# A change to a kernel

A Trainium2 kernel in Tile for eight cores. Each change is traced through the code before it is run; then its result is given, and at the end why.

## The inputs

From the reference program:

~~~python
kernel_name = 'mk_prb_d1_jaxref_r8_8b841f'
~~~

The reference program's inputs, by name, type and shape, before any split over the cores:

~~~text
L0_attn_x: bfloat16 [4, 1024, 128]
L0_attn_W_in: bfloat16 [128, 128]
L0_attn_Kx: bfloat16 [64, 1, 3]
L0_attn_Kz: bfloat16 [64, 1, 3]
L0_attn_W_xproj: bfloat16 [24, 64]
L0_attn_W_dt: bfloat16 [64, 8]
L0_attn_b_dt: bfloat16 [64]
L0_attn_A_log: bfloat16 [64, 8]
L0_attn_D: bfloat16 [64]
L0_attn_W_out: bfloat16 [128, 128]
L0_ffn_w12: bfloat16 [8, 512, 128]
L0_ffn_w3: bfloat16 [8, 128, 256]
L0_ffn_gate_w: bfloat16 [8, 128]
~~~

## The kernel

This version passes the check below.

~~~python
import ml_dtypes
import numpy as np
import concourse.bass as bass
from concourse import mybir
from concourse.libnrt import PhysicalAddress
from concourse.replica_groups import get_dma_mask_from_physical, logical_to_physical_core_id
A = mybir.ActivationFunctionType
OP = mybir.AluOpType
BF = mybir.dt.bfloat16
F32 = mybir.dt.float32
ALL = ("core_a", "core_b", "hbm")
LNEXP = "natural_log_exp_and_others"
SILU = "silu_and_others"
def input_shard_spec():
    return {
        "L0_attn_x": (("core_a", "core_b"), None, None),
        "L0_attn_W_dt": ("hbm", None),
        "L0_attn_b_dt": ("hbm",),
        "L0_attn_A_log": ("hbm", None),
        "L0_ffn_w12": (ALL, None, None),
        "L0_ffn_w3": (ALL, None, None),
    }
def _phys(arm, rank):
    return logical_to_physical_core_id(arm.logical - arm.logical % 8 + rank)
def _mask(arm, src, dst):
    return get_dma_mask_from_physical(_phys(arm, src), _phys(arm, dst))
def _consts():
    c = np.zeros((128, 128 + 64 + 256 + 256), np.float32)
    c[:, :128] = np.eye(128)
    for k in range(2):
        for p in range(128):
            c[p, 128 + 32 * k + 16 * k + p // 8] = -1.0
        for h in range(2):
            for ch in range(16):
                c[32 * h + 16 * k + ch, 192 + 128 * k + 8 * ch:192 + 128 * k + 8 * ch + 8] = 1.0
    c[:, 576:] = 1.0
    for h in range(2):
        for s in range(8):
            c[32 * h + s, 448 + s:576:8] = 1.0
    return c.astype(ml_dtypes.bfloat16)
ON_POOL = (3, 4, 5, 6, 7, 8, 9)
PRE = 4
POOL_GATES = (3, 4, 5, 6, 7)
def kernel(tc, ins, outs):
    nc = tc.nc
    E = mybir.EngineType
    x = ins["L0_attn_x"]
    out = outs[0]
    cscratch = nc.dram_tensor("cscratch", [64, 512], BF)
    cdram = nc.inline_tensor(_consts(), name="consts")
    with (
        tc.sbuf_pool(name="sb", bufs=1) as sb,
        tc.psum_pool(name="ps", bufs=1) as ps,
        tc.manual_schedule(engines={E.PE, E.Activation, E.DVE, E.Pool, E.SP}),
    ):
        def T(shape, dt, name):
            return sb.tile(shape, dt, name=name)
        def P(tag, shape, dt, name):
            return ps.tile(shape, dt, name=name, tag=tag, bufs={"m": 1, "h1": 2, "h2": 3, "po": 2}[tag])
        X = T([128, 4, 2, 128], BF, "X")
        Xo = T([128, 2, 2, 128], BF, "Xo")
        w12n = T([128, 2, 2, 128], BF, "w12n")
        w3n = T([128, 256], BF, "w3n")
        cst = T([128, 704], BF, "cst")
        win = T([128, 128], BF, "win")
        kk = T([128, 3], BF, "kk")
        wx0 = T([24, 64], BF, "wx0")
        al = T([128, 2], BF, "al")
        bdt = T([64, 1], BF, "bdt")
        wdtn = T([32, 8], BF, "wdtn")
        won = T([128, 128], BF, "won")
        dcb = T([128, 1], BF, "dcb")
        gwn = T([8, 128], BF, "gwn")
        ident = cst[:, :128]
        def xsrc(h):
            return x[0, 512 * h:512 * h + 512, :].rearrange("(b p j) d -> p b j d", p=128, j=2)
        nc.sync.dma_start(out=X[:, 0:2], in_=xsrc(0))
        nc.scalar.dma_start(out=X[:, 2:4], in_=xsrc(1))
        nc.sync.dma_start(out=w12n[:], in_=ins["L0_ffn_w12"][0].rearrange("(g p j) d -> p g j d", g=2, j=2))
        nc.scalar.dma_start(out=cst[:], in_=cdram[:])
        nc.sync.dma_start(out=w3n[:], in_=ins["L0_ffn_w3"][0])
        nc.scalar.dma_start(out=win[:], in_=ins["L0_attn_W_in"][:, :])
        nc.gpsimd.dma_start(out=kk[0:64, :], in_=ins["L0_attn_Kx"][:, 0, :])
        nc.gpsimd.dma_start(out=kk[64:128, :], in_=ins["L0_attn_Kz"][:, 0, :])
        nc.scalar.dma_start(out=wx0[:], in_=ins["L0_attn_W_xproj"][:, :])
        nc.gpsimd.dma_start(out=al[:], in_=ins["L0_attn_A_log"][:, :].flatten().rearrange("(k p) -> p k", k=2))
        nc.gpsimd.dma_start(out=gwn[:], in_=ins["L0_ffn_gate_w"][:, :])
        nc.gpsimd.dma_start(out=wdtn[:], in_=ins["L0_attn_W_dt"][:, :])
        pid = nc.partition_id(engines=[E.SP, E.DVE])
        half = pid % 2
        nc.sync.dma_start(
            out=Xo[:],
            in_=x[0, bass.ds(half * 512, 512), :].rearrange("(b p j) d -> p b j d", p=128, j=2),
        )
        nc.sync.dma_start(out=won[:], in_=ins["L0_attn_W_out"][:, :])
        nc.gpsimd.memset(dcb[:], 1.0)
        for h in range(2):
            nc.gpsimd.dma_start(out=bdt[32 * h:32 * h + 32, :], in_=ins["L0_attn_b_dt"][:].unsqueeze(1))
        nc.gpsimd.dma_start(out=dcb[0:64, :], in_=ins["L0_attn_D"][:].unsqueeze(1))
        nc.scalar.preload_act_table_set(LNEXP)
        eps = T([128, 1], F32, "eps")
        nc.vector.memset(eps[:], 1e-5)
        xnT = T([128, 1026], BF, "xnT")
        nc.vector.memset(xnT[:, 0:1], 0.0)
        nc.vector.memset(xnT[:, 1025:1026], 0.0)
        zeros = T([128, 512], BF, "zeros")
        nc.vector.memset(zeros[:], 0.0)
        def warm(dst, n):
            for _ in range(n):
                nc.tensor.matmul(dst, lhsT=zeros[:, :dst.shape[0]], rhs=zeros[:, :dst.shape[1]], start=True, stop=True,
                                 skip_group_check=True)
        wall = T([128, 8, 768], BF, "wall")
        ysend = T([32, 1024], BF, "ysend")
        yall = T([32, 2, 8, 512], BF, "yall")
        res = [T([128, 256], BF, f"res{b}") for b in range(2)]
        rall = [T([128, 8, 256], BF, f"rall{b}") for b in range(2)]
        with tc.collective(replica_groups=[list(range(8))],
                           shared_outs=[wall[:], yall[:], rall[0][:], rall[1][:]], sems=5) as cc:
            s_w, s_y0, s_y1, s_0, s_1 = cc.sems
            pwm = P("h2", [128, 512], F32, "pwm")
            warm(pwm[:], 5)
            pe1 = P("po", [128, 6, 128], BF, "pe1")
            for g in range(2):
                for j in range(2):
                    nc.tensor.transpose(pe1[:, 2 * g + j, :], w12n[:, g, j, :], ident)
            for j in range(2):
                nc.tensor.transpose(pe1[:, 4 + j, :], w3n[:, j::2], ident)
            warm(pwm[:], 2)
            st = T([128, 8, 6], F32, "st")
            rstd = T([128, 8], F32, "rstd")
            nb = T([128, 8], F32, "nb")
            m2 = T([128, 8], F32, "m2")
            d1 = T([128, 8], F32, "d1")
            q1 = T([128, 8], F32, "q1")
            lv = T([128, 8], F32, "lv")
            xn = T([128, 8, 128], BF, "xn")
            Xv = X[:].rearrange("p b j d -> p (b j) d")
            for i in range(8):
                nc.vector.bn_stats(st[:, i, :], Xv[:, i, :])
            nc.vector.tensor_tensor(d1[:], st[:, :, 1], st[:, :, 4], op=OP.subtract)
            nc.vector.tensor_tensor(q1[:], st[:, :, 2], st[:, :, 5], op=OP.add)
            nc.vector.tensor_tensor(d1[:], d1[:], d1[:], op=OP.mult)
            nc.vector.scalar_tensor_tensor(q1[:], d1[:], 32.0, q1[:], op0=OP.mult, op1=OP.add)
            nc.vector.tensor_tensor(m2[:], st[:, :, 1], st[:, :, 4], op=OP.add)
            a_abs = T([128, 2], F32, "a_abs")
            nc.scalar.activation(a_abs[:], al[:], A.Abs)
            a_e = T([128, 2], F32, "a_e")
            nc.scalar.activation(a_e[:], a_abs[:], A.Exp, scale=-1.0)
            a_l = T([128, 2], F32, "a_l")
            nc.scalar.activation(a_l[:], a_e[:], A.Ln, bias=1.0)
            nc.scalar.activation(lv[:], q1[:], A.Ln, scale=1.0 / 128, bias=eps[:])
            nc.scalar.activation(rstd[:], lv[:], A.Exp, scale=-0.5)
            wsend = T([128, 768], BF, "wsend")
            nc.scalar.activation(wsend[:], pe1[:].rearrange("p a b -> p (a b)"), A.Copy)
            inc = cc.remote_dma_broadcast_einops(wall[:], wsend[:], remote_sem=s_w, repeat="R p f -> S p R f")
            cc.wait_inc(s_w, inc, acquire=[wall[:]])
            nc.scalar.preload_act_table_set(SILU)
            wxr = T([24, 2, 2, 32], BF, "wxr")
            nc.vector.tensor_copy(wxr[:, :, 0, :], wx0[:, bass.ds(half * 32, 32)].unsqueeze(1).to_broadcast([24, 2, 32]))
            nc.vector.tensor_copy(wxr[:, :, 1, :], wx0[:, bass.ds(32 - half * 32, 32)].unsqueeze(1).to_broadcast([24, 2, 32]))
            pxw = P("m", [128, 24], BF, "pxw")
            nc.tensor.transpose(pxw[:], wxr[:].rearrange("r a b c -> r (a b c)"), cst[0:24, 0:24])
            pdt = P("h2", [8, 32], BF, "pdt")
            nc.tensor.transpose(pdt[:], wdtn[:], cst[0:32, 0:32])
            pgw = P("h2", [128, 8], BF, "pgw")
            nc.tensor.transpose(pgw[:], gwn[:], cst[0:8, 0:8])
            kf = T([128, 3], F32, "kf")
            nc.vector.tensor_copy(kf[:], kk[:])
            wk = T([128, 3, 128], BF, "wk")
            for k in range(3):
                nc.vector.tensor_scalar(wk[:, k, :], win[:], kf[:, k:k + 1], None, op0=OP.mult)
            nc.vector.scalar_tensor_tensor(nb[:], m2[:], -0.5, rstd[:], op0=OP.mult, op1=OP.mult)
            pw = P("po", [128, 3, 128], BF, "pw")
            for k in range(3):
                nc.tensor.transpose(pw[:, k, :], wk[:, k, :], ident)
            pr = P("h2", [128, 4, 128], BF, "pr")
            for i in range(4):
                nc.tensor.transpose(pr[:, i, :], Xo[:, i // 2, i % 2, :], ident)
            px = [P("h1", [128, 4, 128], BF, f"px{h}") for h in range(2)]
            wkR = T([128, 3, 64], BF, "wkR")
            wkT = T([128, 3, 128], BF, "wkT")
            def norm(eng, i):
                eng.tensor_scalar(xn[:, i, :], Xv[:, i, :], rstd[:, i:i + 1], nb[:, i:i + 1], op0=OP.mult, op1=OP.add)
            for i in (3, 7):
                norm(nc.gpsimd, i)
            for i in (0, 1, 2):
                norm(nc.vector, i)
            gwT = T([128, 8], BF, "gwT")
            nc.vector.tensor_copy(gwT[:], pgw[:])
            nc.vector.tensor_copy(wkR[:, :, 0:32], pw[:, :, bass.ds(half * 32, 32)])
            for i in (4, 5, 6):
                norm(nc.vector, i)
            nc.vector.tensor_copy(wkR[:, :, 32:64], pw[:, :, bass.ds(32 - half * 32, 32)])
            for i in range(8):
                nc.tensor.transpose(px[i // 4][:, i % 4, :], xn[:, i, :], ident)
            wdtT = T([8, 32], BF, "wdtT")
            nc.vector.tensor_copy(wdtT[:], pdt[:])
            wbc = T([128, 2, 16], BF, "wbc")
            nc.vector.tensor_copy(wbc[:], pxw[:, 8:24].unsqueeze(1).to_broadcast([128, 2, 16]))
            def xnT_out(h):
                return xnT[:, 1 + 512 * h:513 + 512 * h].rearrange("q (b p j) -> q b j p", b=2, j=2)
            nc.scalar.activation(xnT_out(0), px[0][:].rearrange("q (b j) p -> q b j p", b=2), A.Copy)
            xr = T([128, 4, 128], BF, "xr")
            nc.scalar.activation(xr[:], pr[:], A.Copy)
            nc.vector.tensor_copy(xnT_out(1), px[1][:].rearrange("q (b j) p -> q b j p", b=2))
            nc.scalar.activation(wkT[:], pw[:], A.Copy)
            bdf = T([64, 1], F32, "bdf")
            nc.gpsimd.tensor_copy(bdf[:], bdt[:])
            dcf = T([128, 1], F32, "dcf")
            nc.gpsimd.tensor_copy(dcf[:], dcb[:])
            pg = P("h2", [128, 5, 8], F32, "pg")
            nc.tensor.matmul(pg[:, 4, :], lhsT=cst[:, 576:704], rhs=gwT[:], start=True, stop=False, skip_group_check=True)
            pc = P("h1", [128, 512], F32, "pc")
            warm(pc[:], 3)
            for i in range(4):
                nc.tensor.matmul(pg[:, i, :], lhsT=xr[:, i, :], rhs=gwT[:], start=False, stop=(i == 3), skip_group_check=True)
            rsto = T([128, 4], F32, "rsto")
            nc.vector.tensor_copy(rsto[:], rstd[:, bass.ds(half * 4, 4)])
            mo = T([128, 4], F32, "mo")
            nc.vector.tensor_copy(mo[:], m2[:, bass.ds(half * 4, 4)])
            xnTo = T([128, 514], BF, "xnTo")
            nc.vector.tensor_copy(xnTo[:], xnT[:, bass.ds(half * 512, 514)])
            cor = T([128, 4, 8], F32, "cor")
            nc.vector.tensor_tensor(cor[:], pg[:, 4:5, :].to_broadcast([128, 4, 8]), mo[:].unsqueeze(2).to_broadcast([128, 4, 8]), op=OP.mult)
            sc = T([128, 4, 8], F32, "sc")
            nc.vector.scalar_tensor_tensor(sc[:], cor[:], -0.5, pg[:, 0:4, :], op0=OP.mult, op1=OP.add)
            top = T([128, 4, 8], F32, "top")
            for i in range(4):
                nc.vector.max(top[:, i, :], sc[:, i, :])
            mid = T([128, 4], F32, "mid")
            nc.vector.tensor_tensor(mid[:], top[:, :, 0], top[:, :, 1], op=OP.add)
            mk = T([128, 4, 8], F32, "mk")
            nc.vector.tensor_tensor(mk[:], sc[:], top[:, :, 1:2].to_broadcast([128, 4, 8]), op=OP.is_ge)
            th = T([128, 4, 8], F32, "th")
            nc.vector.scalar_tensor_tensor(th[:], mid[:].unsqueeze(2).to_broadcast([128, 4, 8]), -0.5, sc[:],
                                           op0=OP.mult, op1=OP.add)
            nc.vector.tensor_tensor(th[:], th[:], rsto[:].unsqueeze(2).to_broadcast([128, 4, 8]), op=OP.mult)
            for h in range(2):
                for k in range(3):
                    nc.tensor.matmul(pc[64 * h:64 * h + 64, :], lhsT=wkR[:, k, :], rhs=xnT[:, 512 * h + k:512 * h + k + 512],
                                     start=(k == 0), stop=(k == 2))
            xb = T([128, 512], BF, "xb")
            nc.scalar.activation(xb[:], pc[:], A.Silu)
            xe = T([128, 2, 1024], BF, "xe")
            for h in range(2):
                for k in range(2):
                    nc.sync.dma_start(
                        out=xe[:, k, 512 * h:512 * h + 512],
                        in_=xb[64 * h + 16 * k:64 * h + 16 * k + 16, :].unsqueeze(1).to_broadcast([16, 8, 512]))
            pmd = P("m", [128, 32], F32, "pmd")
            nc.tensor.matmul(pmd[:], lhsT=wxr[0:8].rearrange("r a b c -> r (a b c)"), rhs=wdtT[:], start=True, stop=True)
            wdt = T([128, 32], BF, "wdt")
            nc.vector.tensor_copy(wdt[:], pmd[:])
            nc.scalar.activation(th[:], th[:], A.Tanh)
            xF = T([128, 2, 2, 128], BF, "xF")
            nc.vector.tensor_copy(xF[:], xnTo[:, 1:513].rearrange("q (b p j) -> q b j p", b=2, j=2))
            gt = T([128, 4, 8], BF, "gt")
            nc.vector.scalar_tensor_tensor(gt[:], th[:], 1.0, mk[:], op0=OP.add, op1=OP.mult)
            pbc = P("po", [64, 512], F32, "pbc")
            warm(pbc[:], 2)
            for h in range(2):
                nc.tensor.matmul(pbc[32 * h:32 * h + 32, :], lhsT=wbc[64 * h:64 * h + 64].rearrange("q r n -> q (r n)"),
                                 rhs=xb[64 * h:64 * h + 64, :], start=True, stop=True)
            pgt = P("h1", [8, 4, 128], BF, "pgt")
            for i in range(4):
                nc.tensor.transpose(pgt[:, i, :], gt[:, i, :], ident)
            bct = T([64, 512], BF, "bct")
            nc.scalar.activation(bct[:], pbc[:], A.Tanh)
            nc.sync.dma_start(out=cscratch[:, :], in_=bct[:])
            gtT = T([8, 512], BF, "gtT")
            nc.vector.tensor_scalar(gtT[:], pgt[:].rearrange("e i p -> e (i p)"), 0.5, None, op0=OP.mult)
            gbc = T([128, 8, 512], BF, "gbc")
            for e in POOL_GATES:
                (nc.gpsimd if e < 6 else nc.sync).dma_start(out=gbc[:, e, :], in_=gtT[e:e + 1, :].unsqueeze(1).to_broadcast([1, 128, 512]))
            be = T([128, 1024], BF, "be")
            ce = T([128, 1024], BF, "ce")
            for n, dst in ((0, be), (8, ce)):
                for h in range(2):
                    nc.sync.dma_start(
                        out=dst[:, 512 * h:512 * h + 512],
                        in_=cscratch[32 * h + n:32 * h + n + 8, :].unsqueeze(0).to_broadcast([16, 8, 512]))
            xg = T([128, 8, 512], BF, "xg")
            xFf = xF[:].rearrange("q b j p -> q (b j p)")
            units = [(b, e) for b in range(2) for e in range(8)]
            hids, sl1s = {}, {}
            h1s, h2s = {}, {}
            def mm1(i, tag="h1"):
                b, e = units[i]
                h1s[i] = P(tag, [128, 2, 256], F32, "h1")
                for c in range(2):
                    nc.tensor.matmul(h1s[i][:, c, :], lhsT=wall[:, e, 128 * c:128 * c + 128],
                                     rhs=xF[:, b].rearrange("q j p -> q (j p)"), start=(c == 0), stop=(c == 1), skip_group_check=True)
            def mm2(i, fill=0):
                b, e = units[i]
                h2s[i] = P("h2", [128, 2, 256], F32, "h2")
                warm(h2s[i][:].rearrange("p c t -> p (c t)"), fill)
                for c in range(2):
                    nc.tensor.matmul(h2s[i][:, c, :], lhsT=wall[:, e, 256 + 128 * c:384 + 128 * c],
                                     rhs=xg[:, e, 256 * b:256 * b + 256], start=(c == 0), stop=(c == 1), skip_group_check=True)
            def silu(i):
                sl1s[i] = sb.tile([128, 2, 256], BF, name="sl1", tag="sl1", bufs=10)
                nc.scalar.activation(sl1s[i][:], h1s[i][:], A.Silu)
            def mult(i):
                hid = sb.tile([128, 2, 256], BF, name="hid", tag="hid", bufs=10)
                hids[i] = hid
                if i in ON_POOL:
                    h2c = sb.tile([128, 2, 256], BF, name="h2c", tag="h2c", bufs=6)
                    nc.scalar.activation(h2c[:], h2s[i][:], A.Copy)
                    nc.gpsimd.tensor_tensor(hid[:], h2c[:], sl1s[i][:], op=OP.mult)
                else:
                    nc.vector.tensor_tensor(hid[:], h2s[i][:], sl1s[i][:], op=OP.mult)
            def down(i):
                b, e = units[i]
                for j in range(2):
                    for c in range(2):
                        nc.tensor.matmul(po[b][:, j, :], lhsT=hids[i][:, c, 128 * j:128 * j + 128],
                                         rhs=wall[:, e, 512 + 128 * c:640 + 128 * c], start=False, stop=False, skip_group_check=True)
            def gate_psum(e):
                pgb = P("h2", [128, 512], F32, "pgb")
                nc.tensor.matmul(pgb[:], lhsT=cst[0:8, e:e + 1].to_broadcast([8, 128]), rhs=gtT[:], start=True, stop=True)
                nc.vector.tensor_tensor(xg[:, e, :], xFf, pgb[:], op=OP.mult)
            for i in range(2):
                mm1(i)
            mm1(2, "po")
            mm1(3, "m")
            for i in range(3):
                gate_psum(i)
            pd = P("po", [64, 512], F32, "pd")
            for h in range(2):
                nc.tensor.matmul(pd[32 * h:32 * h + 32, :], lhsT=wdt[64 * h:64 * h + 64, :], rhs=xb[64 * h:64 * h + 64, :],
                                 start=True, stop=True)
            for i in range(PRE):
                silu(i)
            for i in range(3):
                mm2(i)
            pwo = P("h1", [128, 128], BF, "pwo")
            nc.tensor.transpose(pwo[:], won[:], ident)
            pwy = P("m", [32, 2, 128], BF, "pwy")
            for h in range(2):
                nc.tensor.transpose(pwy[:, h, :], won[:, 32 * h:32 * h + 32], ident)
            nc.scalar.preload_act_table_set(LNEXP)
            na = T([128, 2], F32, "na")
            nc.vector.scalar_tensor_tensor(na[:], al[:], 0.0, a_l[:], op0=OP.max, op1=OP.add)
            nc.vector.tensor_scalar(na[:], na[:], 1e-4, -1.0, op0=OP.add, op1=OP.mult)
            q = T([128, 2, 1024], BF, "q")
            dec = T([128, 2, 1024], F32, "dec")
            u = T([128, 2, 1024], BF, "u")
            drv = T([128, 2, 1024], F32, "drv")
            ss = T([128, 2, 1024], BF, "ss")
            steps = [(0, 0), (1, 0), (0, 1), (1, 1)]
            et = T([64, 512], F32, "et")
            nc.scalar.activation(et[:], pd[:], A.Exp, bias=bdf[:])
            woD = T([128, 128], BF, "woD")
            nc.scalar.activation(woD[:], pwo[:], A.Copy, scale=dcf[:])
            woY = T([32, 2, 128], BF, "woY")
            nc.scalar.activation(woY[:], pwy[:], A.Copy)
            mult(0)
            mult(1)
            nc.vector.tensor_scalar(et[:], et[:], float(np.expm1(1e-4)), float(np.expm1(1.0)), op0=OP.max, op1=OP.min)
            delta = T([64, 512], BF, "delta")
            nc.scalar.activation(delta[:], et[:], A.Ln, bias=1.0)
            mult(2)
            for h in range(2):
                s = slice(512 * h, 512 * h + 512)
                nc.vector.tensor_tensor(u[:, :, s], xe[:, :, s], be[:, s].unsqueeze(1).to_broadcast([128, 2, 512]), op=OP.mult)
            for k, h in steps:
                s = slice(512 * h, 512 * h + 512)
                pq = P("h1", [128, 512], F32, "pq")
                nc.tensor.matmul(pq[:], lhsT=cst[32 * h:32 * h + 32, 192 + 128 * k:320 + 128 * k],
                                 rhs=delta[32 * h:32 * h + 32, :], start=True, stop=True)
                nc.scalar.activation(dec[:, k, s], pq[:], A.Exp, scale=na[:, k:k + 1])
            po = [P("po", [128, 2, 128], F32, f"po{b}") for b in range(2)]
            for b in range(2):
                nc.tensor.matmul(po[b][:].rearrange("p a d -> p (a d)"), lhsT=ident, rhs=Xo[:, b].rearrange("p j d -> p (j d)"),
                                 start=True, stop=False, skip_group_check=True)
            pz = P("m", [128, 512], F32, "pz")
            for k in range(3):
                nc.tensor.matmul(pz[:], lhsT=wkT[:, k, :], rhs=xnTo[:, k:k + 512], start=(k == 0), stop=(k == 2))
            nc.scalar.preload_act_table_set(SILU)
            def gate(e, eng):
                eng.tensor_tensor(xg[:, e, :], xFf, gbc[:, e, :], op=OP.mult)
            for e in POOL_GATES:
                gate(e, nc.gpsimd)
            def clamp(k, s):
                nc.vector.tensor_scalar(dec[:, k, s], dec[:, k, s], 1e-4, None, op0=OP.max)
            def drive(k, s):
                nc.vector.scalar_tensor_tensor(drv[:, k, s], dec[:, k, s], 1.0, u[:, k, s], op0=OP.subtract, op1=OP.mult)
            def scan(k, h):
                s = slice(512 * h, 512 * h + 512)
                init = 0.0 if h == 0 else ss[:, k, 511:512]
                nc.vector.tensor_tensor_scan(ss[:, k, s], dec[:, k, s], drv[:, k, s], init, op0=OP.mult, op1=OP.add)
            def outm(s):
                nc.vector.tensor_tensor(q[:, :, s], ss[:, :, s], ce[:, s].unsqueeze(1).to_broadcast([128, 2, 512]), op=OP.mult)
            lo, hi = slice(0, 512), slice(512, 1024)
            clamp(0, lo)
            drive(0, lo)
            clamp(1, lo)
            scan(0, 0)
            drive(1, lo)
            clamp(slice(0, 2), hi)
            scan(1, 0)
            drive(slice(0, 2), hi)
            outm(lo)
            scan(0, 1)
            scan(1, 1)
            outm(hi)
            pys = {}
            def y_sum(h):
                pys[h] = P("m", [32, 512], F32, "py")
                for k in range(2):
                    nc.tensor.matmul(pys[h][:], lhsT=cst[:, 128 + 32 * k:160 + 32 * k], rhs=q[:, k, 512 * h:512 * h + 512],
                                     start=(k == 0), stop=(k == 1))
            def y_send(h):
                nc.scalar.activation(ysend[:, 512 * h:512 * h + 512], pys[h][:], A.Copy)
                sem = (s_y0, s_y1)[h]
                inc = cc.remote_dma_broadcast_einops(yall[:, h], ysend[:, 512 * h:512 * h + 512], remote_sem=sem,
                                                     repeat="R c t -> S c R t")
                cc.wait_inc(sem, inc, acquire=[yall[:, h]])
            def start_po(b):
                for j in range(2):
                    nc.tensor.matmul(po[b][:, j, :], lhsT=xz[:, 256 * b + j:256 * b + 256:2], rhs=woD[:], start=False, stop=False,
                                     skip_group_check=True)
            yo = T([32, 2, 512], BF, "yo")
            def get_y():
                yf = yall[:].rearrange("c h r t -> c (h r t)")
                for h in range(2):
                    nc.vector.tensor_copy(yo[:, h, :], yf[:, bass.ds(half * 4096 + (pid // 2) * 1024 + h * 512, 512)])
            def y_mm(b):
                for j in range(2):
                    for h in range(2):
                        nc.tensor.matmul(po[b][:, j, :], lhsT=yo[:, h, 256 * b + j:256 * b + 256:2], rhs=woY[:, h, :],
                                         start=False, stop=False, skip_group_check=True)
            def finish(b):
                nc.scalar.activation(res[b][:], po[b][:].rearrange("p a d -> p (a d)"), A.Copy)
                sem = (s_0, s_1)[b]
                ov = out[:, :, :].rearrange("g (h b p j) d -> b p (g h) (j d)", h=2, b=2, j=2)
                for arm in tc.SwitchCoreId([E.Pool, E.SP], n=128):
                    r = arm.logical % 8
                    dst = PhysicalAddress.from_phys(_phys(arm, 0), node_id=arm.node_id_4)
                    cc.remote_dma(rall[b][:, r, :], res[b][:], remote_sem=sem, pid=dst.pnc, routing_id=dst.rid,
                                  dma_engine_mask=_mask(arm, r, 0))
                    if r == 0:
                        cc.wait_inc(sem, sum(_mask(arm, k, 0).bit_count() for k in range(8)), acquire=[rall[b][:]])
                        nc.sync.dma_start(out=ov[b], in_=rall[b][:])
            xz = T([128, 512], BF, "xz")
            nc.scalar.activation(xz[:], pz[:], A.Silu)
            def run(plan):
                calls = dict(s=silu, m=mult, a=mm1, b=mm2, d=down, Y=y_sum, S=y_send, F=finish)
                for op in plan.split():
                    if op == "P":
                        start_po(0)
                        start_po(1)
                    elif op == "G":
                        get_y()
                    elif op == "Z":
                        y_mm(0)
                        y_mm(1)
                    else:
                        calls[op[0]](int(op[1:]))
            mm1(4)
            mm1(5)
            for i in range(3, 6):
                mm2(i)
            for i in range(3):
                down(i)
            mult(3)
            run("s4 m4 a6 b6 s5 m5 a7 b7 P s6 m6 a8 b8 d3 s7 Y0 m7 a9 b9 d4 s8 S0 m8 a10 b10 d5 s9 m9 a11 b11 d6 s10 m10 "
                "a12 b12 d7 s11 m11 a13 b13 d8 s12 Y1 m12 a14 b14 d9 S1 s13 m13 a15 b15 d10 s14 G m14 d11 s15 m15 d12 Z F0 d13 d14 d15 F1")
~~~

## The check

Each version is built for the chip and then run in the instruction-level simulator with its race detector on. The run must end, and the outputs must be finite and agree with the reference within bounds. A version can fail by a data race, a semaphore race, a deadlock, NaN or inf, wrong values, a read of memory that it has not written, or a refusal by the build. The simulator fills memory that was never written with NaN and refuses most reads of bytes that still belong to an earlier tile. Tile gives a tile its slot at its first write; tiles of one tag take their slots in the order in which the code first writes them, while other ready work may be reordered; a deadlock over slots is found when the kernel is built. The race detector takes semaphore waits and drains, with what follows from them, as order. Queue order serves between TensorE's matmuls and transposes, except in the row-tile case below; on another engine it does not order a compute instruction's write after an earlier compute instruction's read, whatever the distance. It also counts as data races, when nothing orders them, two engines on one PSUM bank and 32-partition quadrant, reads included; two matmuls from different row tiles of one tiling mode into one bank and quadrant; and two Pool instructions in which different Q7 cores both read or both write the same 16 partitions, the cores being counted from each operand's start partition. A wait on an engine's compute instruction covers its earlier compute instructions. Most reads of SBUF or PSUM bytes last written under another tensor's name are refused, padding included.

## Change 1, to the kernel above

~~~diff
--- before.py
+++ after.py
@@ -267,6 +267,9 @@
             bct = T([64, 512], BF, "bct")
             nc.scalar.activation(bct[:], pbc[:], A.Tanh)
             nc.sync.dma_start(out=cscratch[:, :], in_=bct[:])
+            na = T([128, 2], F32, "na")
+            nc.vector.scalar_tensor_tensor(na[:], al[:], 0.0, a_l[:], op0=OP.max, op1=OP.add)
+            nc.vector.tensor_scalar(na[:], na[:], 1e-4, -1.0, op0=OP.add, op1=OP.mult)
             gtT = T([8, 512], BF, "gtT")
             nc.vector.tensor_scalar(gtT[:], pgt[:].rearrange("e i p -> e (i p)"), 0.5, None, op0=OP.mult)
             gbc = T([128, 8, 512], BF, "gbc")
@@ -321,10 +324,11 @@
                 nc.vector.tensor_tensor(xg[:, e, :], xFf, pgb[:], op=OP.mult)
             for i in range(2):
                 mm1(i)
+            gate_psum(0)
             mm1(2, "po")
+            gate_psum(1)
             mm1(3, "m")
-            for i in range(3):
-                gate_psum(i)
+            gate_psum(2)
             pd = P("po", [64, 512], F32, "pd")
             for h in range(2):
                 nc.tensor.matmul(pd[32 * h:32 * h + 32, :], lhsT=wdt[64 * h:64 * h + 64, :], rhs=xb[64 * h:64 * h + 64, :],
@@ -339,9 +343,6 @@
             for h in range(2):
                 nc.tensor.transpose(pwy[:, h, :], won[:, 32 * h:32 * h + 32], ident)
             nc.scalar.preload_act_table_set(LNEXP)
-            na = T([128, 2], F32, "na")
-            nc.vector.scalar_tensor_tensor(na[:], al[:], 0.0, a_l[:], op0=OP.max, op1=OP.add)
-            nc.vector.tensor_scalar(na[:], na[:], 1e-4, -1.0, op0=OP.add, op1=OP.mult)
             q = T([128, 2, 1024], BF, "q")
             dec = T([128, 2, 1024], F32, "dec")
             u = T([128, 2, 1024], BF, "u")
@@ -350,37 +351,36 @@
             steps = [(0, 0), (1, 0), (0, 1), (1, 1)]
             et = T([64, 512], F32, "et")
             nc.scalar.activation(et[:], pd[:], A.Exp, bias=bdf[:])
+            mult(0)
+            nc.vector.tensor_scalar(et[:], et[:], float(np.expm1(1e-4)), float(np.expm1(1.0)), op0=OP.max, op1=OP.min)
+            delta = T([64, 512], BF, "delta")
+            nc.scalar.activation(delta[:], et[:], A.Ln, bias=1.0)
+            mult(1)
+            mult(2)
+            for h in range(2):
+                s = slice(512 * h, 512 * h + 512)
+                nc.vector.tensor_tensor(u[:, :, s], xe[:, :, s], be[:, s].unsqueeze(1).to_broadcast([128, 2, 512]), op=OP.mult)
             woD = T([128, 128], BF, "woD")
             nc.scalar.activation(woD[:], pwo[:], A.Copy, scale=dcf[:])
             woY = T([32, 2, 128], BF, "woY")
             nc.scalar.activation(woY[:], pwy[:], A.Copy)
-            mult(0)
-            mult(1)
-            nc.vector.tensor_scalar(et[:], et[:], float(np.expm1(1e-4)), float(np.expm1(1.0)), op0=OP.max, op1=OP.min)
-            delta = T([64, 512], BF, "delta")
-            nc.scalar.activation(delta[:], et[:], A.Ln, bias=1.0)
-            mult(2)
-            for h in range(2):
-                s = slice(512 * h, 512 * h + 512)
-                nc.vector.tensor_tensor(u[:, :, s], xe[:, :, s], be[:, s].unsqueeze(1).to_broadcast([128, 2, 512]), op=OP.mult)
+            po = [P("po", [128, 2, 128], F32, f"po{b}") for b in range(2)]
+            for b in range(2):
+                nc.tensor.matmul(po[b][:].rearrange("p a d -> p (a d)"), lhsT=ident, rhs=Xo[:, b].rearrange("p j d -> p (j d)"),
+                                 start=True, stop=False, skip_group_check=True)
+            mm2(3)
             for k, h in steps:
                 s = slice(512 * h, 512 * h + 512)
                 pq = P("h1", [128, 512], F32, "pq")
                 nc.tensor.matmul(pq[:], lhsT=cst[32 * h:32 * h + 32, 192 + 128 * k:320 + 128 * k],
                                  rhs=delta[32 * h:32 * h + 32, :], start=True, stop=True)
                 nc.scalar.activation(dec[:, k, s], pq[:], A.Exp, scale=na[:, k:k + 1])
-            po = [P("po", [128, 2, 128], F32, f"po{b}") for b in range(2)]
-            for b in range(2):
-                nc.tensor.matmul(po[b][:].rearrange("p a d -> p (a d)"), lhsT=ident, rhs=Xo[:, b].rearrange("p j d -> p (j d)"),
-                                 start=True, stop=False, skip_group_check=True)
-            pz = P("m", [128, 512], F32, "pz")
-            for k in range(3):
-                nc.tensor.matmul(pz[:], lhsT=wkT[:, k, :], rhs=xnTo[:, k:k + 512], start=(k == 0), stop=(k == 2))
-            nc.scalar.preload_act_table_set(SILU)
             def gate(e, eng):
                 eng.tensor_tensor(xg[:, e, :], xFf, gbc[:, e, :], op=OP.mult)
             for e in POOL_GATES:
                 gate(e, nc.gpsimd)
+            mult(3)
+            nc.scalar.preload_act_table_set(SILU)
             def clamp(k, s):
                 nc.vector.tensor_scalar(dec[:, k, s], dec[:, k, s], 1e-4, None, op0=OP.max)
             def drive(k, s):
@@ -443,11 +443,12 @@
                         cc.wait_inc(sem, sum(_mask(arm, k, 0).bit_count() for k in range(8)), acquire=[rall[b][:]])
                         nc.sync.dma_start(out=ov[b], in_=rall[b][:])
             xz = T([128, 512], BF, "xz")
-            nc.scalar.activation(xz[:], pz[:], A.Silu)
             def run(plan):
                 calls = dict(s=silu, m=mult, a=mm1, b=mm2, d=down, Y=y_sum, S=y_send, F=finish)
                 for op in plan.split():
-                    if op == "P":
+                    if op == "X":
+                        nc.scalar.activation(xz[:], pz[:], A.Silu)
+                    elif op == "P":
                         start_po(0)
                         start_po(1)
                     elif op == "G":
@@ -459,10 +460,12 @@
                         calls[op[0]](int(op[1:]))
             mm1(4)
             mm1(5)
-            for i in range(3, 6):
-                mm2(i)
+            mm2(4)
+            mm2(5)
             for i in range(3):
                 down(i)
-            mult(3)
-            run("s4 m4 a6 b6 s5 m5 a7 b7 P s6 m6 a8 b8 d3 s7 Y0 m7 a9 b9 d4 s8 S0 m8 a10 b10 d5 s9 m9 a11 b11 d6 s10 m10 "
-                "a12 b12 d7 s11 m11 a13 b13 d8 s12 Y1 m12 a14 b14 d9 S1 s13 m13 a15 b15 d10 s14 G m14 d11 s15 m15 d12 Z F0 d13 d14 d15 F1")
+            pz = P("m", [128, 512], F32, "pz")
+            for k in range(3):
+                nc.tensor.matmul(pz[:], lhsT=wkT[:, k, :], rhs=xnTo[:, k:k + 512], start=(k == 0), stop=(k == 2))
+            run("s4 m4 a6 b6 s5 m5 a7 b7 d3 s6 m6 a8 b8 d4 s7 m7 a9 b9 Y0 d5 s8 m8 a10 b10 S0 d6 s9 m9 a11 b11 d7 s10 a12 b12 "
+                "s11 a13 d8 Y1 s12 a14 S1 d9 s13 a15 X P m10 b13 s14 m11 b14 s15 d10 m12 b15 d11 m13 d12 G m14 d13 Z F0 m15 d14 d15 F1")
~~~

### Trace

1. Diff in order.
 - The `na` pair (DVE) moves up beside `gtT`, reading `al` and `a_l`.
 - `gate_psum(0..2)` interleave with `mm1(0..3)` (tags h1, po, m, h2).
 - After `et`: the order becomes `mult(0)`, the clamp of `et`, `delta`, `mult(1)`, `mult(2)`, `u`, then `woD`/`woY`.
 - The two `po` tiles and their opening matmuls move ahead of the `pq` loop.
 - `mm2(3)` now stands before the `pq` loop; `mult(3)` follows the Pool gates.
 - The SILU preload follows `mult(3)`.
 - `pz` (tag m) is written after the `down` calls; its reader, the `xz` Silu, becomes plan letter `X`.
 - The plan string is rewritten.

2. `na` early. Could it read something unwritten? `al` is loaded by a DMA at the top, and `nc.scalar.activation(a_l[:], a_e[:], A.Ln, bias=1.0)` comes before `wsend`. Both producers precede it in the code, both inputs are [128, 2] in SBUF, and the only later reader is the Exp scale. That closes.

3. `gate_psum` interleaving. `pgb` uses h2, three slots. Earlier h2 tiles are `pwm`, `pdt`, `pgw`, `pr`, `pg`, and all of their readers (`wsend` aside, which reads po) stand above. `mm1(2, "po")` needs a po slot: `pw` is read by `wkR`/`wkT`, and `pbc` by the `bct` Tanh, all earlier. `mm1(3, "m")` needs `pmd` gone, which the `wdt` copy reads earlier. Then `mm2(0..2)` need the three `pgb` slots, released by the DVE products in `gate_psum`, also earlier. No cycle arises here.

4. The po tag after the move: pe1, pw, pbc, h1[2], pd, po0, po1. po0 needs h1[2] released by `silu(2)`; po1 needs pd released by the Exp into `et`. Both ScalarE reads precede the move in code and depend on nothing later. The order is sound.

5. The h1 tag: `pwo` takes the slot of h1[0] after `silu(0)`, and pq number 0 the slot of h1[1] after `silu(1)`. pq number 1 needs a free slot: either pwo, read by `woD`, or pq number 0, read by its Exp. On ScalarE, `woD` stands after `delta` and before the Exps, and needs only `pwo` and `dcf`. `delta` waits for DVE's clamp, which waits for `mult(0)`, which needs h2[0] and sl1[0]. All exist. No cycle.

6. `mm2(3)` in its new place. For slots, h2 holds h2[0..2], and h2[3] needs `mult(0)`, which is earlier. For data, `units[3]` is (0, 3), so the matmul reads `rhs=xg[:, e, 256 * b:256 * b + 256]` with e = 3, b = 0: columns xg[:, 3, 0:256]. Who writes these? `gate_psum` was called for 0, 1, 2 only. Expert 3 is in `POOL_GATES`, and its writer is `for e in POOL_GATES: gate(e, nc.gpsimd)`, which now stands after the `pq` loop, below `mm2(3)`. In the old code `mm2(3)` stood below the gates. Dependencies are recorded from the access history in code order, so the later Pool write becomes a write after this read, not its producer. The matmul therefore takes bytes that nothing has written, which the simulator holds as NaN. That is a real fault, of kind G, provided the build gets as far as running.

7. The m tag, bufs 1. In code order: pxw, pmd, h1[3], pwy, pz, py(0), py(1). `pwy` needs `silu(3)`, which is earlier; `pz` needs `woY` to have read `pwy`, also earlier. So `pz` gets the one slot once PE reaches its three matmuls, after `down(2)`. Its only reader is now `nc.scalar.activation(xz[:], pz[:], A.Silu)` under `X`.

8. Where does `X` fall against the next user of m? The plan reads "... a9 b9 Y0 d5 s8 m8 a10 b10 S0 d6 ... Y1 s12 a14 S1 d9 s13 a15 X P ...". `Y0` calls `P("m", [32, 512], F32, "py")` and its first matmul must take the slot, so it waits for `pz` to be released, which means for `X`. `X` is a ScalarE instruction. In ScalarE's code order `s8`, then `S0`, then `s9` to `s12`, `S1`, `s13` come before `X`. `S0` is `nc.scalar.activation(ysend[...], pys[h][:], A.Copy)` with h = 0: it reads py(0), which Y0 must write.

9. The chain: PE at Y0 waits for ScalarE's X; X is queued behind S0; S0 waits for Y0. Could ScalarE run X ahead of S0? `tc.manual_schedule(engines={E.PE, E.Activation, E.DVE, E.Pool, E.SP})` names Activation and PE, and the kernel is hand-ordered by the plan, which reads as keeping code order on those queues. The Trainium skill's PSUM page says that ScalarE's queue is strict FIFO, so once emitted in that order X cannot overtake S0 on the chip. The body of `manual_schedule` is not shown, so a scheduler that hoists X would break the cycle; the names given point against that.

10. Could py(0) go first, with pz after it? Tiles of one tag are first written in code order, and the `pz` matmuls stand before `run(...)`. Could it take another bank? `"m": 1` in `P`, and tags total 1 + 2 + 3 + 2 = 8, all PSUM banks. The old code issued the `xz` Silu before `run`, so py(0) found the slot free; that release is what the move took away.

11. The rest of the plan. h2: b12 comes with h2[10], h2[11] live and `m9` done, so three slots suffice; b13 follows m10, b14 follows m11, b15 follows m12. h1: a13 follows s11, a14 follows s12, a15 follows s13. hid: d12 follows m12, d13 follows m13, d15 follows m15. `sl1` runs ahead of `mult` by at most a handful, within 10 slots. `P` follows `X`, so `xz` is written before `start_po`. `G` follows `S1`. None of these adds a fault.

12. Weighing. Two faults stand. The slot cycle over tag m (pz, X, S0, Y0) holds on every schedule that keeps ScalarE's code order, and a slot deadlock is found while the kernel is built. The unwritten read of xg[:, 3] by `mm2(3)` would show only when the simulator runs, either as a refused read or as NaN. The build comes first, so the deadlock is the likelier first failure; should the scheduler hoist X, the unwritten read would be met instead.

Verdict before the run: it deadlocks (chance of passing: 2 in 100).

### Result

The version deadlocked.

~~~text
concourse.bass_interp.DeadlockException: Deadlock detected!
Tile py_548 (needed by I-549, InstMatmult from kernel.py::411) is waiting for a slot of tag 'm' of pool 'ps' (bufs=1); all of that tag's slots are held by pz_488.
If the tiles on a line above must be live at the same time, raise bufs= for their tag or give some of them another tag.
Core 0, ins I-550, InstMatmult from kernel.py::411 deadlocked waiting for instruction I-549, InstMatmult from kernel.py::411 to start in instruction I-550
Core 0, ins I-551, InstMatmult from kernel.py::319 deadlocked waiting for instruction I-550, InstMatmult from kernel.py::411 to start in instruction I-551
Core 0, ins I-552, InstMatmult from kernel.py::319 deadlocked waiting for instruction I-551, InstMatmult from kernel.py::319 to start in instruction I-552
Core 0, ins I-553, InstMatmult from kernel.py::319 deadlocked waiting for instruction I-552, InstMatmult from kernel.py::319 to start in instruction I-553
Core 0, ins I-562, InstMatmult from kernel.py::294 deadlocked waiting for instruction I-554, InstMatmult from kernel.py::319 to start in instruction I-562
Core 0, ins I-563, InstMatmult from kernel.py::294 deadlocked waiting for instruction I-562, InstMatmult from kernel.py::294 to start in instruction I-563
Core 0, ins I-565, InstMatmult from kernel.py::301 deadlocked waiting for instruction I-563, InstMatmult from kernel.py::294 to start in instruction I-565
Core 0, ins I-566, InstMatmult from kernel.py::301 deadlocked waiting for instruction I-565, InstMatmult from kernels/tile_own_e
~~~

## Trying a fix

Steps 8 and 9 found it: py_548, needed by I-549, is the `Y0` tile, and pz_488 holds the only slot of tag 'm'. `X` must precede `Y0`. Step 6's unwritten xg[:, 3] read is separate; `mm2(3)` must follow the Pool gates.

~~~diff
--- before.py
+++ after.py
@@ -369,5 +369,4 @@
                 nc.tensor.matmul(po[b][:].rearrange("p a d -> p (a d)"), lhsT=ident, rhs=Xo[:, b].rearrange("p j d -> p (j d)"),
                                  start=True, stop=False, skip_group_check=True)
-            mm2(3)
             for k, h in steps:
                 s = slice(512 * h, 512 * h + 512)
@@ -380,4 +379,5 @@
             for e in POOL_GATES:
                 gate(e, nc.gpsimd)
+            mm2(3)
             mult(3)
             nc.scalar.preload_act_table_set(SILU)
@@ -468,4 +468,4 @@
             for k in range(3):
                 nc.tensor.matmul(pz[:], lhsT=wkT[:, k, :], rhs=xnTo[:, k:k + 512], start=(k == 0), stop=(k == 2))
-            run("s4 m4 a6 b6 s5 m5 a7 b7 d3 s6 m6 a8 b8 d4 s7 m7 a9 b9 Y0 d5 s8 m8 a10 b10 S0 d6 s9 m9 a11 b11 d7 s10 a12 b12 "
-                "s11 a13 d8 Y1 s12 a14 S1 d9 s13 a15 X P m10 b13 s14 m11 b14 s15 d10 m12 b15 d11 m13 d12 G m14 d13 Z F0 m15 d14 d15 F1")
+            run("s4 m4 a6 b6 s5 m5 a7 b7 d3 s6 m6 a8 b8 d4 s7 m7 a9 b9 X Y0 d5 s8 m8 a10 b10 S0 d6 s9 m9 a11 b11 d7 s10 a12 b12 "
+                "s11 a13 d8 Y1 s12 a14 S1 d9 s13 a15 P m10 b13 s14 m11 b14 s15 d10 m12 b15 d11 m13 d12 G m14 d13 Z F0 m15 d14 d15 F1")
~~~

`X` now reads pz before `Y0` claims tag m and before `S0` on ScalarE, so the cycle opens; `P` still follows `X`. `mm2(3)` now follows the Pool write of xg[:, 3] and precedes `mult(3)`. Its h2 slot needs only `mult(0)`, and the pq Exps wait for nothing from it. No slot count rises. The rewritten plan keeps every silu, mult and down ahead of its slot's reuse; a hidden order fault remains the small risk. Chance of passing: 88 in 100.

The patched version passed the check.

The run confirms that the patches together pass; it was not run on a chip. It tested neither hunk alone, so the `mm2(3)` hunk is not proven. "`X` must precede `Y0`" is too strong: by the rule below it is enough that `X` stands ahead of `S0` on ScalarE, since `s8` and the `h2c` Copy of `m8`, the only ScalarE instructions between `Y0` and `S0`, read what PE wrote before `Y0` (not run). "`mm2(3)` must follow the Pool gates" is too strong as well: it needs only the gate of expert 3 above it. The patch cures the cycle. It moves `X` from after `a15` to after `b9`, still later than before the change, and gives up `mm2(3)` ahead of the `pq` loop. Moving the gate loop above `mm2(3)` would keep the latter.

## Why change 1 failed

The rule is one of slots: with one slot in a tag, the reader of the tile that holds it may not stand, on its own engine's queue, behind an instruction that waits for the first write of the tag's next tile, or for anything queued behind that write. The rule comes from the message and from the order of first writes. Before the change the `xz` Silu stood ahead of `run(...)`, so it released the slot before any letter of the plan asked for it. That ScalarE keeps the written order is likely, from `tc.manual_schedule(engines={...})`.

On a chip. The build stops while the instructions are being ordered, so no program exists and nothing reaches a chip.

The trace in hindsight. Steps 7 to 10 decided it, and they hold. The banks recount to 1 + 2 + 3 + 2 = 8.

Step 9 rested partly on a guess, since the body of `manual_schedule` is not printed. The deadlock fits it, and the message settles step 10's question: `pz` already held the slot when py(0) needed it.

Step 6 named a second fault, the read of `xg[:, 3, 0:256]` by `mm2(3)`. The code supports it, but no run showed it: the deadlock came first, and the patched version mends both at once, with `mm2(3)` below the gate loop.

To carry over. When the reader of a PSUM tile whose tag has one slot is moved later in a hand-ordered plan, list the next tiles of its tag and check that the reader does not stand, on its own engine's queue, behind an instruction that waits for the first write of one of them or for anything queued behind it. When a matmul is moved earlier, check that the writer of each operand still precedes it.
